# A change to a kernel

A Trainium2 kernel in raw Bass. Each change is traced through the code before it is run; then its result is given, and at the end why.

## The inputs

From the reference program:

~~~python
kernel_name = 'mk_xattn_ffn_d1_seqx_r8_17efa5'
~~~

The reference program's inputs, by name, type and shape:

~~~text
x: float32 [32, 64, 512]
ctx_4096: float32 [32, 64, 512]
L0_xattn_Wq: float32 [64, 64]
L0_xattn_bq: float32 [64]
L0_xattn_Wk: float32 [64, 64]
L0_xattn_bk: float32 [64]
L0_xattn_Wv: float32 [64, 64]
L0_xattn_bv: float32 [64]
L0_xattn_Wo: float32 [64, 64]
L0_xattn_bo: float32 [64]
L0_ffn_qweight: int32 [64, 512]
L0_ffn_qzeros: int32 [4, 64]
L0_ffn_scales: float16 [4, 512]
L0_ffn_g_idx: int32 [512]
L0_ffn_bias: float16 [512]
~~~

## The kernel

This version passes the check below. Parts that the changes do not touch are left out, as marked.

~~~python
from contextlib import ExitStack
import concourse.bass as bass
from concourse import mybir
F32 = mybir.dt.float32
BF16 = mybir.dt.bfloat16
F16 = mybir.dt.float16
I32 = mybir.dt.int32
ALU = mybir.AluOpType
ACT = mybir.ActivationFunctionType
AX = mybir.AxisListType
P = 128
B, C, T = 32, 64, 512
H, WIN = 8, 16
HD = C // H
PAIRS = 2
NB = 2 * PAIRS
STEPS = B // NB
QB = 16
KB = 32
NU = T // QB
LEFT = WIN // 2
TP = (NU - 1) * QB + KB
OCT = 8
NQ = NU // 4
SLOTS = 8
GROUPS, IN_F, OUT_F = 4, 512, 512
NIB = 8
KC = IN_F // P
EPS = 1e-5
MASKED = -1e30
T_LAG, AV_LAG = 4, 5
S_BANKS = 3
LEVELS = 5
LAST_ON_BANK = {0: 6, 1: 7, 2: 5}
class Step:
    def __init__(self, i, k):
        self.i, self.k = i, k
        self.par = k % 2
    def after(self, per, event=0):
        return self.i * (2 * per) + (self.k * per + event + 1)
    def before(self, per):
        return self.i * (2 * per) + self.k * per
    def shift(self, d):
        return Step(self.i, self.k + d)
def run_steps(eng, step):
    step(Step(0, 0), False, True, True)
    step(Step(0, 1), True, True, True)
    with eng.Fori(0, (STEPS - 4) // 2) as i:
        step(Step(i, 2), True, True, True)
        step(Step(i, 3), True, True, True)
    step(Step(0, STEPS - 2), True, True, True)
    step(Step(0, STEPS - 1), True, True, False)
    step(Step(0, STEPS), True, False, False)
def build(nc, x, ctx_in, wq, bq, wk, bk, wv, bv, wo, bo, qweight, qzeros, scales, g_idx, bias, out):
    x_v = x.rearrange("(n q b) c t -> n (b c) q t", q=PAIRS, b=2)
    ctx_v = ctx_in.rearrange("(n q b) c t -> n (b c) q t", q=PAIRS, b=2)
    out_v = out.rearrange("(n q b) c t -> n (b c) q t", q=PAIRS, b=2)
    with ExitStack() as es:
        def sb(name, shape, dt=F32):
            return es.enter_context(nc.sbuf_tensor(name, shape, dt))
        def ps(name):
            return es.enter_context(nc.psum_tensor(name, [P, 512], F32))
        def sem(name):
            return es.enter_context(nc.semaphore(name))
        x_sb = sb("x_sb", [P, PAIRS, T])
# ... lines 66 to 77 left out
        v_parts = sb("v_parts", [P, 2, 2 * NU * KB], F16)
        v_diag = sb("v_diag", [P, 2 * 2, NU, NB, KB], F16)
        row_max = sb("row_max", [P, S_BANKS, 16], BF16)
        probs = sb("probs", [P, NU // OCT, OCT, NB, KB])
        tree = sb("tree", [P, 16, 30])
        row_sum = sb("row_sum", [P, 2, 16])
# ... lines 84 to 115 left out
        head_of_col = sb("head_of_col", [P, 4])
        batch_of_row = sb("batch_of_row", [P, NB])
        w_ffn = sb("w_ffn", [P, KC, OUT_F], F16)
        scratch = v_diag[:, :, :, :, :].rearrange("p a u b c -> p (a u b c)")
# ... lines 120 to 122 left out
        def carve(at, n, dt):
            size = {I32: 2, F32: 2, F16: 1}[dt]
            return scratch[:, at:at + n * size].bitcast(dt)
        part_i = carve(0, 4, I32)
        part_f = carve(8, 4, F32)
# ... lines 128 to 179 left out
        v_main = sem("v_main")
        v_rest = sem("v_rest")
        v_diag_ready = sem("v_diag_ready")
        scored = sem("scored")
        maxed = sem("maxed")
# ... lines 185 to 191 left out
        p_rest = sem("p_rest")
        valued = sem("valued")
        owned = sem("owned")
        att_ready = sem("att_ready")
# ... lines 196 to 199 left out
        x2_rest = sem("x2_rest")
        ft_done = sem("ft_done")
        ft_out = sem("ft_out")
        ff_done = sem("ff_done")
        ff_out = sem("ff_out")
        ffb_ready = sem("ffb_ready")
        out_ready = sem("out_ready")
        N_LOADS = 2 * (2 + 2 + 4) + 6 + 2 * NB + 1 + KC + 3
        def x_row(at, view):
            if isinstance(at.i, int):
                return view[2 * at.i + at.k]
            return view[bass.ds(at.i * 2 + at.k, 1), :, :, :].rearrange("n p q t -> (n p) q t")
        def bank_of_probs(k):
            return probs[:, k // 2, :, k % 2:NB:2, :]
        block = es.enter_context(nc.Block())
        @block.sync
        def _(sp):
            def load(at):
                if at.k > 0:
                    sp.wait_ge(xn_ready, at.before(2))
                sp.dma_start(x_sb[:, :, :], x_row(at, x_v)).then_inc(x_in, 16)
                if at.k > 0:
                    sp.wait_ge(k_done, at.before(2))
                    sp.wait_ge(v_done, at.before(2))
                sp.dma_start(c_sb[:, :, :], x_row(at, ctx_v)).then_inc(c_in, 16)
            def load_residual(at):
                sp.wait_ge(x1_ready, at.before(2))
                sp.dma_start(xr_sb[:, :, :], x_row(at, x_v)).then_inc(xr_in, 16)
            def store(at):
                for pr in range(PAIRS):
                    sp.wait_ge(out_ready, at.after(2, pr))
                    sp.dma_start(x_row(at, out_v)[:, pr, :], x1[:, pr, :]).then_inc(stored[pr], 16)
# ... lines 232 to 244 left out
            for b in range(2):
# ... lines 246 to 248 left out
                sp.dma_start(bo_sb[r, :], bo.unsqueeze(1)).then_inc(setup_loaded, 16)
            for b in range(NB):
                for half in range(2):
                    sp.dma_start(bv_sb[b * 32:b * 32 + 32, half:half + 1],
# ... lines 253 to 262 left out
            load_residual(Step(0, 0))
            with sp.Fori(0, (STEPS - 4) // 2) as i:
                for k in (3, 4):
                    load(Step(i, k))
                    load_residual(Step(i, k - 2))
                    store(Step(i, k - 3))
            load(Step(0, STEPS - 1))
            load_residual(Step(0, STEPS - 3))
            store(Step(0, STEPS - 4))
            load_residual(Step(0, STEPS - 2))
            store(Step(0, STEPS - 3))
            load_residual(Step(0, STEPS - 1))
            store(Step(0, STEPS - 2))
            store(Step(0, STEPS - 1))
            for pr in range(PAIRS):
                sp.wait_ge(stored[pr], 16 * STEPS)
        @block.gpsimd
        def _(pool):
# ... lines 281 to 289 left out
            def root(at, mv, var_done, rs, rs_done):
                pool.wait_ge(var_done, at.after(2, 1))
                pool.tensor_tensor(rs[:, :], mv[:, :, 1], eps[:, :], ALU.add).then_inc(rs_done, 1)
                pool.wait_ge(rs_done, at.after(2, 0))
                pool.tensor_tensor(rs[:, :], rs[:, :], minus_half[:, :], ALU.pow).then_inc(rs_done, 1)
            def rest_of_pair(at, pr):
                pool.wait_ge(q_out, at.after(2, pr))
                if pr == 0:
                    pool.wait_ge(q_diag_ready, at.before(1))
                pool.tensor_tensor(q_parts[:, 1, pr, :], q32[:, :], q_parts[:, 0, pr, :],
                                   ALU.subtract).then_inc(q_rest, 1)
                pool.wait_ge(k_out, at.after(2, pr))
                real = slice(LEFT, LEFT + T)
                pool.tensor_tensor(k_parts[at.par][:, 1, pr, real], k32[:, :],
                                   k_parts[at.par][:, 0, pr, real], ALU.subtract).then_inc(k_rest, 1)
            def rest_of_v(at):
                pool.wait_ge(v_main, at.after(1))
                pool.tensor_tensor(v_parts[:, 1, :], vt32[:, :], v_parts[:, 0, :],
                                   ALU.subtract).then_inc(v_rest, 1)
            def sum_rows(at, k):
                pool.wait_ge(exped, at.after(8, k))
                src, width, lo = bank_of_probs(k), KB // 2, 0
                for level in range(LEVELS):
                    a, b = src[..., 0:width], src[..., width:2 * width]
                    if level:
                        pool.wait_ge(summing, at.after(8 * LEVELS, LEVELS * k + level - 1))
                    if level == LEVELS - 1:
                        if at.k > 0 or k >= 2:
                            pool.wait_ge(inverted, at.before(8) + k - 1)
                        dst = row_sum[:, k % 2, :].unsqueeze(2)
                    else:
                        dst = tree[:, :, lo:lo + width]
                        src = dst
                    if level == 0:
                        dst = dst.rearrange("p (u q) w -> p u q w", q=PAIRS)
                    pool.tensor_tensor(dst, a, b, ALU.add).then_inc(summing, 1)
                    lo += width
                    width //= 2
            def normalise(at, k):
                pool.wait_ge(inverted, at.after(8, k))
                src = bank_of_probs(k)
                inv = inv_sum[:, k % 2, :].rearrange("p (u q) -> p u q", q=PAIRS)
                pool.tensor_tensor(src, src, inv.unsqueeze(3).broadcast_to([P, OCT, PAIRS, KB]),
                                   ALU.mult).then_inc(normed, 1)
            def step(at, prev, cur, nxt):
                for s in range(SLOTS):
                    if s >= 1 and cur:
                        sum_rows(at, s - 1)
                    if s == 0 and prev:
                        sum_rows(at.shift(-1), 7)
                    if s >= 2 and cur:
                        normalise(at, s - 2)
                    if s < 2 and prev:
                        normalise(at.shift(-1), s + 6)
                    if nxt and s == 0:
                        root(at.shift(1), mean_var, x_var, rstd, x_rstd)
                    if prev and s == 5:
                        root(at.shift(-1), mean_var2, x1_var, rstd2, x1_rstd)
                    if nxt and s == 3:
                        rest_of_pair(at.shift(1), 0)
                    if nxt and s == 4:
                        rest_of_pair(at.shift(1), 1)
                    if nxt and s == 6:
                        rest_of_v(at.shift(1))
            root(Step(0, 0), mean_var, x_var, rstd, x_rstd)
            rest_of_pair(Step(0, 0), 0)
            rest_of_pair(Step(0, 0), 1)
            rest_of_v(Step(0, 0))
            run_steps(pool, step)
        @block.scalar
        def _(act):
            act.wait_ge(setup_loaded, 16 * N_LOADS)
            def q_and_k_out(at, pr):
                act.wait_ge(q_done, at.after(2, pr))
                if not (at.k == 0 and pr == 0):
                    act.wait_ge(q_rest, at.before(2) + pr)
                if not at.k == 0 and pr == 0:
                    act.wait_ge(q_diag_ready, at.before(1))
                act.activation(q32[:, :], ps_m[0][:, :], ACT.Identity, bias=bq_sb[:, 0:1])
                act.activation(q_parts[:, 0, pr, :], ps_m[0][:, :], ACT.Identity,
                               bias=bq_sb[:, 0:1]).then_inc(q_out, 1)
                act.wait_ge(k_done, at.after(2, pr))
                if not (at.k == 0 and pr == 0):
                    act.wait_ge(k_rest, at.before(2) + pr)
                act.activation(k32[:, :], ps_m[1][:, :], ACT.Identity, bias=bk_sb[:, 0:1])
                act.activation(k_parts[at.par][:, 0, pr, LEFT:LEFT + T], ps_m[1][:, :], ACT.Identity,
                               bias=bk_sb[:, 0:1]).then_inc(k_out, 1)
            def v_half_out(at, half):
                act.wait_ge(v_done, at.after(2, half))
                act.wait_ge(vt_ready, at.before(2))
                act.activation(v32[:, half, LEFT:LEFT + T], ps_m[half][:, :], ACT.Identity,
                               bias=bv_sb[:, half:half + 1]).then_inc(v_out, 1)
            def main_of_v(at):
                act.wait_ge(vt_ready, at.after(2, 1))
                act.wait_ge(v_diag_ready, at.before(2))
                act.activation(v_parts[:, 0, :], vt32[:, :], ACT.Copy).then_inc(v_main, 1)
            def exp_bank(at, k):
                act.wait_ge(shifted, at.after(8, k))
                if at.k > 0:
                    act.wait_ge(turned, at.shift(-1).after(8, 2 * (k // 2) + 1))
                act.activation(bank_of_probs(k),
                               ps_s[k % S_BANKS][:, :].rearrange("p (u q w) -> p u q w", q=PAIRS, w=KB),
                               ACT.Exp, scale=float(HD) ** -0.5).then_inc(exped, 1)
            def main_of_probs(at, q):
                act.wait_ge(turned, at.after(8, q))
                if at.k > 0 or q >= 2:
                    act.wait_ge(valued, at.before(8) + q - 1)
                act.activation(pt[:, q % 2, 0, :, :],
                               ps_t[q % 2][:, :].rearrange("p (u c) -> p u c", c=P), ACT.Copy).then_inc(p_main, 1)
            def main_of_x2(at, pr):
                act.wait_ge(x2_ready, at.after(2, pr))
                act.wait_ge(ft_done, at.before(2) + pr)
                act.activation(x2_parts[:, pr, 0, :], x2[:, pr, :], ACT.Copy).then_inc(x2_main, 1)
            def x2_turned_out(at, pr):
                act.wait_ge(ft_done, at.after(2, pr))
                act.wait_ge(ff_done, at.before(2) + pr)
                act.activation(x2t[:, pr, :], ps_m[pr][:, :].bitcast(F16), ACT.Copy).then_inc(ft_out, 1)
            def ffn_out(at, pr):
                act.wait_ge(ff_done, at.after(2, pr))
                act.wait_ge(ffb_ready, at.before(2) + pr)
                act.activation(ff16[:, :], ps_m[pr][:, :], ACT.Copy).then_inc(ff_out, 1)
            def step(at, prev, cur, nxt):
                for s in range(SLOTS):
                    if s >= 1 and cur:
                        exp_bank(at, s - 1)
                    if s == 0 and prev:
                        exp_bank(at.shift(-1), 7)
                    if nxt and s in (2, 3):
                        q_and_k_out(at.shift(1), s - 2)
                    if s >= T_LAG and cur:
                        main_of_probs(at, s - T_LAG)
                    if s < T_LAG and prev:
                        main_of_probs(at.shift(-1), s + SLOTS - T_LAG)
                    if nxt and s == 4:
                        v_half_out(at.shift(1), 0)
                        v_half_out(at.shift(1), 1)
                    if nxt and s == 6:
                        main_of_v(at.shift(1))
                    if prev and s == 6:
                        main_of_x2(at.shift(-1), 0)
                        main_of_x2(at.shift(-1), 1)
                    if prev and s == 7:
                        for pr in range(PAIRS):
                            x2_turned_out(at.shift(-1), pr)
                        for pr in range(PAIRS):
                            ffn_out(at.shift(-1), pr)
            q_and_k_out(Step(0, 0), 0)
            q_and_k_out(Step(0, 0), 1)
            v_half_out(Step(0, 0), 0)
            v_half_out(Step(0, 0), 1)
            main_of_v(Step(0, 0))
            run_steps(act, step)
        @block.vector
        def _(dve):
            done = [0]
            def in_order(instruction):
                done[0] += 1
                instruction.then_inc(consts, 1)
                dve.wait_ge(consts, done[0])
            for par in range(2):
                in_order(dve.memset(k_parts[par][:, :, :, :], 0.0))
            in_order(dve.memset(v32[:, :, :], 0.0))
            dve.wait_ge(iotas, 3)
            in_order(dve.tensor_scalar(part_i[:, 1:2], part_i[:, 0:1], 63, None, ALU.bitwise_and))
            in_order(dve.tensor_scalar(part_i[:, 2:3], part_i[:, 1:2], 3, None, ALU.logical_shift_right))
            in_order(dve.tensor_scalar(part_i[:, 3:4], part_i[:, 0:1], 5, None, ALU.logical_shift_right))
            in_order(dve.tensor_scalar(shift_i[:, 0:1], part_i[:, 0:1], 7, 2, ALU.bitwise_and,
                                       ALU.logical_shift_left))
# ... lines 458 to 461 left out
            in_order(dve.tensor_copy(t_f[:, :], t_i[:, :]))
            in_order(dve.tensor_scalar(ident[:, :], col_f[:, :], part_f[:, 0:1], None, ALU.is_equal))
            in_order(dve.tensor_scalar(minus_ident[:, :], ident[:, :], -1.0, None, ALU.mult))
            in_order(dve.tensor_copy(ident16[:, :], ident[:, :]))
            in_order(dve.tensor_scalar(row_pick[:, :], t_f[:, :], part_f[:, 1:2], None, ALU.is_equal))
            in_order(dve.tensor_scalar(head_of_row[:, :], col_f[:, 0:H], part_f[:, 2:3], None, ALU.is_equal))
            in_order(dve.tensor_scalar(batch_of_row[:, :], col_f[:, 0:NB], part_f[:, 3:4], None, ALU.is_equal))
            in_order(dve.tensor_scalar(t_f[:, 0:KB], col_f[:, 0:KB], part_f[:, 1:2], None, ALU.subtract))
            in_order(dve.tensor_scalar(lo_f[:, :], t_f[:, 0:KB], 0.0, MASKED, ALU.is_lt, ALU.mult))
            in_order(dve.tensor_scalar(hi_f[:, :], t_f[:, 0:KB], float(WIN - 1), MASKED, ALU.is_gt, ALU.mult))
            in_order(dve.tensor_tensor(lo_f[:, :], lo_f[:, :], hi_f[:, :], ALU.add))
            in_order(dve.tensor_copy(window[:, :, :], lo_f[:, :].unsqueeze(1).broadcast_to([P, 16, KB])))
            in_order(dve.tensor_copy(part_f[:, 0:1], shift_i[:, 1:2]))
            in_order(dve.tensor_scalar(head_of_col[:, :], col_f[:, 0:4], part_f[:, 0:1], None, ALU.is_equal))
            dve.wait_ge(setup_loaded, 16 * N_LOADS)
            in_order(dve.tensor_copy(part_f[:, 0:1], part_i[:, 0:1]))
# ... lines 478 to 486 left out
            in_order(dve.tensor_scalar(g, g, 0.0, float(GROUPS - 1), ALU.max, ALU.min))
            in_order(dve.tensor_scalar(hot_h[0:GROUPS, :], g, part_f[0:GROUPS, 0:1], None, ALU.is_equal))
            hot_at = done[0]
            in_order(dve.tensor_tensor(nib_i[:, :], word_i[:, :],
                                       shift_i[:, 0:1].broadcast_to([P, KC * OUT_F]),
                                       ALU.logical_shift_right))
            in_order(dve.tensor_scalar(nib_i[:, :], nib_i[:, :], 15, None, ALU.bitwise_and))
            in_order(dve.tensor_copy(nib_f[:, :], nib_i[:, :]))
            for c in range(KC):
# ... lines 496 to 505 left out
            assert hot_at == HOT_AT, hot_at
            def moments(at, src, st, stats_done, mv, var_done):
                for pr in range(PAIRS):
                    dve.bn_stats(st[:, pr, :], src[:, pr, :]).then_inc(stats_done, 1)
                dve.wait_ge(stats_done, at.after(2, 1))
                dve.memset(gate[:, :], 0.0)
                for pr in range(PAIRS):
                    dve.bn_aggr(mv[:, pr, :], st[:, pr, :]).then_inc(var_done, 1)
            def normed_rows(at, src, dst, mv, rs, ready):
                for pr in range(PAIRS):
                    dve.tensor_scalar(dst[:, pr, :], src[:, pr, :], mv[:, pr, 0:1], rs[:, pr:pr + 1],
                                      ALU.subtract, ALU.mult).then_inc(ready, 1)
            def moments_x(at):
                dve.wait_ge(x_in, at.before(16) + 16)
                moments(at, x_sb, stats, x_stats, mean_var, x_var)
            def norm_x(at):
                dve.wait_ge(x_rstd, at.after(2, 1))
                dve.wait_ge(q_done, at.before(2))
                normed_rows(at, x_sb, xn, mean_var, rstd, xn_ready)
            def q_diagonals(at, heads):
                if heads[0] == 0:
                    dve.wait_ge(q_rest, at.after(2, 1))
                    if at.k >= 2:
                        dve.wait_ge(scored, at.shift(-1).before(8))
                src = q_parts[:, :, :, :].rearrange("p a q t -> p (a q t)").rearrange("p (u t) -> p u t", t=QB)
                for h in heads:
                    op = dve.tensor_scalar(q_diag[at.par][:, :, h, :], src, head_of_row[:, h:h + 1], None, ALU.mult)
                if heads[-1] == H - 1:
                    op.then_inc(q_diag_ready, 1)
            def turn_v(at, half):
                dve.wait_ge(v_out, at.after(2, half))
                if half == 0:
                    dve.wait_ge(v_rest, at.before(1))
                keys = v32[:, half, :]
                src = bass.AP(keys.tensor, keys.offset, [keys.ap[0], [QB, NU], [1, KB]])
                dst = vt32[:, half * NU * KB:(half + 1) * NU * KB].rearrange("p (u c) -> p u c", c=KB)
                dve.transpose(dst, src).then_inc(vt_ready, 1)
            def v_diagonals(at, part):
                dve.wait_ge(v_rest, at.after(1))
                dve.wait_ge(valued, at.before(8) - (4 if part == 0 and at.k else 0))
                blocks = slice(part * NU // 2, (part + 1) * NU // 2)
                src = v_parts[:, :, :].rearrange("p a (f u c) -> p (a f) u c", f=2, c=KB)[:, :, blocks, :]
                for b in range(NB):
                    op = dve.tensor_scalar(v_diag[:, :, blocks, b, :], src, batch_of_row[:, b:b + 1], None, ALU.mult)
                op.then_inc(v_diag_ready, 1)
            def maxima(at, k):
                dve.wait_ge(scored, at.after(8, k))
                dve.tensor_reduce(row_max[:, k % S_BANKS, :],
                                  ps_s[k % S_BANKS][:, :].rearrange("p (c w) -> p c w", w=KB),
                                  AX.X, ALU.max).then_inc(maxed, 1)
            def invert(at, k):
                dve.wait_ge(summing, at.after(8 * LEVELS, LEVELS * k + LEVELS - 1))
                if at.k > 0 or k >= 2:
                    dve.wait_ge(normed, at.before(8) + k - 1)
                dve.reciprocal(inv_sum[:, k % 2, :], row_sum[:, k % 2, :]).then_inc(inverted, 1)
            def rest_of_probs(at, q):
                dve.wait_ge(p_main, at.after(8, q))
                dve.tensor_tensor(pt[:, q % 2, 1, :, :], ps_t[q % 2][:, :].rearrange("p (u c) -> p u c", c=P),
                                  pt[:, q % 2, 0, :, :], ALU.subtract).then_inc(p_rest, 1)
            def own_heads(at, q):
                dve.wait_ge(valued, at.after(8, q))
                if at.k > 0 or q > 0:
                    dve.wait_ge(att_ready, at.before(8) + q)
                mask = head_of_col[:, :].unsqueeze(1).unsqueeze(3).broadcast_to([P, 8, 4, QB])
                dve.tensor_tensor(own[:, :].rearrange("p (a h t) -> p a h t", h=4, t=QB),
                                  ps_o[:, :].rearrange("p (a h t) -> p a h t", h=4, t=QB),
                                  mask, ALU.mult).then_inc(owned, 1)
                dve.wait_ge(owned, at.after(8, q))
                if q == 0:
                    dve.wait_ge(wo_done, at.before(2))
                dve.tensor_reduce(att[:, q, :, :].rearrange("p f (u t) -> p (f u) t", t=QB),
                                  own[:, :].rearrange("p (a h t) -> p a t h", h=4, t=QB),
                                  AX.X, ALU.add).then_inc(att_ready, 1)
            def residual(at):
                dve.wait_ge(xr_in, at.before(16) + 16)
                for pr in range(PAIRS):
                    dve.wait_ge(wo_done, at.after(2, pr))
                    dve.wait_ge(stored[pr], at.before(16))
                    dve.scalar_tensor_tensor(x1[:, pr, :], ps_m[pr][:, :], bo_sb[:, 0:1], xr_sb[:, pr, :],
                                             ALU.add, ALU.add).then_inc(x1_ready, 1)
            def moments_x1(at):
                dve.wait_ge(x1_ready, at.after(2, 1))
                moments(at, x1, stats2, x1_stats, mean_var2, x1_var)
            def norm_x1(at):
                dve.wait_ge(x1_rstd, at.after(2, 1))
                normed_rows(at, x1, x2, mean_var2, rstd2, x2_ready)
            def rest_of_x2(at, pr):
                dve.wait_ge(x2_main, at.after(2, pr))
                dve.wait_ge(x2_ready, at.after(2, pr))
                dve.tensor_tensor(x2_parts[:, pr, 1, :], x2[:, pr, :], x2_parts[:, pr, 0, :],
                                  ALU.subtract).then_inc(x2_rest, 1)
            def outputs(at, pr):
                dve.wait_ge(ff_out, at.after(2, pr))
                dve.wait_ge(out_ready, at.before(2) + pr)
                dve.tensor_tensor(ffb[:, :], ff16[:, :], bias_sb[:, :], ALU.add).then_inc(ffb_ready, 1)
                dve.wait_ge(ffb_ready, at.after(2, pr))
                dve.tensor_tensor(x1[:, pr, :], x1[:, pr, :], ffb[:, :], ALU.add).then_inc(out_ready, 1)
            def step(at, prev, cur, nxt):
                for s in range(SLOTS):
                    if cur:
                        maxima(at, s)
                    if s >= 2 and cur:
                        invert(at, s - 2)
                    if s < 2 and prev:
                        invert(at.shift(-1), s + 6)
                    if nxt and s == 0:
                        moments_x(at.shift(1))
                    if s >= T_LAG and cur:
                        rest_of_probs(at, s - T_LAG)
                    if s < T_LAG and prev:
                        rest_of_probs(at.shift(-1), s + SLOTS - T_LAG)
                    if s >= AV_LAG and cur:
                        own_heads(at, s - AV_LAG)
                    if s < AV_LAG and prev:
                        own_heads(at.shift(-1), s + SLOTS - AV_LAG)
                    if nxt and s == 0:
                        norm_x(at.shift(1))
                    if nxt and s == 4:
                        q_diagonals(at.shift(1), range(0, 3))
                    if nxt and s == 5:
                        turn_v(at.shift(1), 0)
                        turn_v(at.shift(1), 1)
                        q_diagonals(at.shift(1), range(3, 6))
                    if nxt and s == 6:
                        q_diagonals(at.shift(1), range(6, H))
                    if cur and s in (2, 5):
                        v_diagonals(at, s // 4)
                    if prev and s == 5:
                        residual(at.shift(-1))
                        moments_x1(at.shift(-1))
                    if prev and s == 6:
                        norm_x1(at.shift(-1))
                        rest_of_x2(at.shift(-1), 0)
                        rest_of_x2(at.shift(-1), 1)
                    if prev and s == 7:
                        outputs(at.shift(-1), 0)
                        outputs(at.shift(-1), 1)
            first = Step(0, 0)
            moments_x(first)
            norm_x(first)
            turn_v(first, 0)
            turn_v(first, 1)
            q_diagonals(first, range(H))
            run_steps(dve, step)
        @block.tensor
        def _(pe):
            pe.wait_ge(consts, HOT_AT)
            for c in range(KC):
                hot = hot_h[0:GROUPS, c * P:(c + 1) * P]
                if c:
                    pe.wait_ge(consts, HOT_AT + 3 + 2 * (c - 1) + 1)
                pe.matmul(ps_t[0][:, :], hot, z_h[0:GROUPS, :], start=True, stop=True).then_inc(setup_pe, 1)
                if c:
                    pe.wait_ge(consts, HOT_AT + 3 + 2 * (c - 1) + 2)
                pe.matmul(ps_t[1][:, :], hot, s_h[0:GROUPS, :], start=True, stop=True).then_inc(setup_pe, 1)
            pe.wait_ge(setup_loaded, 16 * N_LOADS)
            for n, tile in enumerate((wq_in, wk_in, wv_in)):
                last = pe.transpose(ps_m[0][:, n * P:(n + 1) * P], tile[:, :], ident[:, :])
            last.then_inc(setup_pe, 1)
            for n in range(4):
                last = pe.transpose(ps_m[1][:, n * P:(n + 1) * P], wo_in[:, n, :], ident[:, :])
            last.then_inc(setup_pe, 1)
            pe.wait_ge(wt_copied, 4)
            def project_q_k(at, pr):
                pe.wait_ge(xn_ready, at.after(2, pr))
                if pr == 0 and at.k > 0:
                    pe.wait_ge(v_out, at.before(2))
                    if at.k > 2:
                        pe.wait_ge(ff_out, at.shift(-2).before(2))
                if pr == 1:
                    pe.wait_ge(q_out, at.after(2, 0))
                pe.matmul(ps_m[0][:, :], wq_t[:, :], xn[:, pr, :], start=True, stop=True).then_inc(q_done, 1)
                if pr == 0:
                    pe.wait_ge(c_in, at.before(16) + 16)
                if pr == 1:
                    pe.wait_ge(k_out, at.after(2, 0))
                pe.matmul(ps_m[1][:, :], wk_t[:, :], c_sb[:, pr, :],
                          start=True, stop=True).then_inc(k_done, 1)
            def project_v(at, half):
                pe.wait_ge(k_out if half else q_out, at.after(2, 1))
                for pr in range(PAIRS):
                    last = pe.matmul(ps_m[half][pr * 64:pr * 64 + 64, :], wv_t[:, half * 64:half * 64 + 64],
                                     c_sb[:, pr, :], start=True, stop=True)
                last.then_inc(v_done, 1)
            def scores(at, k):
                octet, side = k // 2, k % 2
                bank = ps_s[k % S_BANKS]
                if k == 0:
                    pe.wait_ge(q_diag_ready, at.after(1))
                    pe.wait_ge(k_rest, at.after(2, 1))
                if k >= S_BANKS:
                    pe.wait_ge(exped, at.after(8, k - S_BANKS))
                elif at.k > 0:
                    pe.wait_ge(exped, at.shift(-1).after(8, LAST_ON_BANK[k]))
                rows = slice(side * 64, side * 64 + 64)
                pe.matmul(bank[:, :], row_pick[rows, :],
                          window[rows, :, :].rearrange("p c w -> p (c w)"),
                          start=True, stop=False, skip_group_check=True)
                for u in range(OCT):
                    for pr in range(PAIRS):
                        blk = octet * OCT + u
                        cell = (u * PAIRS + pr) * KB
                        for qp, kp in ((0, 0), (0, 1), (1, 0)):
                            last = pe.matmul(bank[:, cell:cell + KB],
                                             q_diag[at.par][rows, (qp * PAIRS + pr) * NU + blk, :, :]
                                             .rearrange("p h t -> p (h t)"),
                                             k_parts[at.par][rows, kp, pr, blk * QB:blk * QB + KB],
                                             start=False, stop=False, skip_group_check=True)
                last.then_inc(scored, 1)
            def shift_scores(at, k):
                pe.wait_ge(maxed, at.after(8, k))
                pe.matmul(ps_s[k % S_BANKS][:, :].rearrange("p (c w) -> p c w", w=KB), minus_ident[:, :],
                          row_max[:, k % S_BANKS, :].unsqueeze(2).broadcast_to([P, 16, KB]),
                          start=False, stop=True, skip_group_check=True).then_inc(shifted, 1)
            def turn_probs(at, q):
                pe.wait_ge(normed, at.after(8, 2 * (q // 2) + 1))
                if at.k > 0 or q >= 2:
                    pe.wait_ge(p_rest, at.before(8) + q - 1)
                for j in range(4):
                    last = pe.transpose(ps_t[q % 2][:, j * P:(j + 1) * P],
                                        probs[:, q // 2, 4 * (q % 2) + j, :, :].rearrange("p b w -> p (b w)"),
                                        ident[:, :])
                last.then_inc(turned, 1)
            def values(at, q):
                if q in (0, NQ // 2):
                    pe.wait_ge(v_diag_ready, at.after(2, q // (NQ // 2)))
                pe.wait_ge(p_rest, at.after(8, q))
                if at.k > 0 or q > 0:
                    pe.wait_ge(owned, at.before(8) + q)
                for half in range(2):
                    for j in range(4):
                        cell = (half * 4 + j) * 64
                        terms = ((0, 0), (0, 1), (1, 0))
                        for n, (vp, pp) in enumerate(terms):
                            last = pe.matmul(ps_o[:, cell:cell + 64],
                                             v_diag[:, vp * 2 + half, 4 * q + j, :, :]
                                             .rearrange("p b c -> p (b c)"),
                                             pt[:, q % 2, pp, j, half * 64:half * 64 + 64],
                                             start=n == 0, stop=n == len(terms) - 1)
                last.then_inc(valued, 1)
            def project_out(at, nxt):
                pe.wait_ge(att_ready, at.after(8, NQ - 1))
                if nxt:
                    pe.wait_ge(v_out, at.shift(2).after(2, 1))
                else:
                    pe.wait_ge(ff_out, at.before(2))
                for pr in range(PAIRS):
                    for half in range(2):
                        last = pe.matmul(ps_m[pr][:, :], wo_t[:, 2 * pr + half, :],
                                         att[:, :, half, :], start=half == 0, stop=half == 1)
                    last.then_inc(wo_done, 1)
            def turn_x2(at, pr):
                pe.wait_ge(x2_rest, at.after(2, pr))
                for part in range(2):
                    for c in range(KC):
                        n = part * KC + c
                        last = pe.transpose(ps_m[pr][:, :].bitcast(F16)[:, n * P:(n + 1) * P],
                                            x2_parts[:, pr, part, c * P:(c + 1) * P], ident16[:, :])
                last.then_inc(ft_done, 1)
            def feed_forward(at, pr):
                pe.wait_ge(ft_out, at.after(2, pr))
                for n in range(2 * KC):
                    last = pe.matmul(ps_m[pr][:, :], x2t[:, pr, n * P:(n + 1) * P], w_ffn[:, n % KC, :],
                                     start=n == 0, stop=n == 2 * KC - 1)
                last.then_inc(ff_done, 1)
            def step(at, prev, cur, nxt):
                for s in range(SLOTS):
                    if cur:
                        scores(at, s)
                    if s >= 1 and cur:
                        shift_scores(at, s - 1)
                    if s == 0 and prev:
                        shift_scores(at.shift(-1), 7)
                    if s >= T_LAG and cur:
                        turn_probs(at, s - T_LAG)
                    if s < T_LAG and prev:
                        turn_probs(at.shift(-1), s + SLOTS - T_LAG)
                    if prev and s == 5:
                        project_out(at.shift(-1), nxt)
                    if s >= AV_LAG and cur:
                        values(at, s - AV_LAG)
                    if s < AV_LAG and prev:
                        values(at.shift(-1), s + SLOTS - AV_LAG)
                    if nxt and s in (1, 2):
                        project_q_k(at.shift(1), s - 1)
                    if nxt and s == 3:
                        project_v(at.shift(1), 0)
                        project_v(at.shift(1), 1)
                    if prev and s == 7:
                        turn_x2(at.shift(-1), 0)
                        turn_x2(at.shift(-1), 1)
                        feed_forward(at.shift(-1), 0)
                        feed_forward(at.shift(-1), 1)
            first = Step(0, 0)
            project_q_k(first, 0)
            project_q_k(first, 1)
            project_v(first, 0)
            project_v(first, 1)
            run_steps(pe, step)
HOT_AT = 3 + 21 + 1 + NIB + 1 + 5
_INS = ['x', 'ctx_4096', 'L0_xattn_Wq', 'L0_xattn_bq', 'L0_xattn_Wk', 'L0_xattn_bk', 'L0_xattn_Wv', 'L0_xattn_bv',
        'L0_xattn_Wo', 'L0_xattn_bo', 'L0_ffn_qweight', 'L0_ffn_qzeros', 'L0_ffn_scales', 'L0_ffn_g_idx',
        'L0_ffn_bias']
def kernel(**inputs):
    import numpy as _np
    import concourse.bacc as _bacc
    from concourse import mybir as _mybir
    from concourse.bass_utils import run_bass_kernel_spmd as _run
    nc = _bacc.Bacc("TRN2", target_bir_lowering=False, num_devices=1)
    arrays, args = {}, []
    for name in _INS:
        a = _np.ascontiguousarray(inputs[name])
        arrays[f"in_{name}"] = a
        args.append(nc.dram_tensor(f"in_{name}", a.shape, _mybir.dt.from_np(a.dtype), kind="ExternalInput").ap())
    result = nc.dram_tensor("result", (B, C, T), F32, kind="ExternalOutput").ap()
    build(nc, *args, result)
    r = _run(nc, [arrays], core_ids=[0])
    return r.results[0]["result"]
~~~

## The check

Each version is built for the chip and then run in the instruction-level simulator with its race detector on. The run must end, and the outputs must be finite and agree with the reference within bounds. A version can fail by a data race, a semaphore race, a deadlock, NaN or inf, wrong values, a read of memory that it has not written, or a refusal by the build. The simulator fills memory that was never written with NaN and refuses most reads of bytes that still belong to an earlier tile.

## Change 1, to the kernel above

~~~diff
--- before.py
+++ after.py
@@ -28,7 +28,7 @@
 KC = IN_F // P
 EPS = 1e-5
 MASKED = -1e30
-T_LAG, AV_LAG = 4, 5
+T_LAG, AV_LAG, OWN_LAG = 3, 4, 5
 S_BANKS = 3
 LEVELS = 5
 LAST_ON_BANK = {0: 6, 1: 7, 2: 5}
@@ -43,14 +43,19 @@
     def shift(self, d):
         return Step(self.i, self.k + d)
 def run_steps(eng, step):
-    step(Step(0, 0), False, True, True)
-    step(Step(0, 1), True, True, True)
+    step(Step(0, 0), False, False, True, True)
+    step(Step(0, 1), False, True, True, True)
     with eng.Fori(0, (STEPS - 4) // 2) as i:
-        step(Step(i, 2), True, True, True)
-        step(Step(i, 3), True, True, True)
-    step(Step(0, STEPS - 2), True, True, True)
-    step(Step(0, STEPS - 1), True, True, False)
-    step(Step(0, STEPS), True, False, False)
+        step(Step(i, 2), True, True, True, True)
+        step(Step(i, 3), True, True, True, True)
+    step(Step(0, STEPS - 2), True, True, True, True)
+    step(Step(0, STEPS - 1), True, True, True, False)
+    step(Step(0, STEPS), True, True, False, False)
+    step(Step(0, STEPS + 1), True, False, False, False)
+def lagged(s, lag, cur, done, at):
+    if s >= lag:
+        return [(at, s - lag)] if cur else []
+    return [(at.shift(-1), s - lag + SLOTS)] if done else []
 def build(nc, x, ctx_in, wq, bq, wk, bk, wv, bv, wo, bo, qweight, qzeros, scales, g_idx, bias, out):
     x_v = x.rearrange("(n q b) c t -> n (b c) q t", q=PAIRS, b=2)
     ctx_v = ctx_in.rearrange("(n q b) c t -> n (b c) q t", q=PAIRS, b=2)
@@ -331,24 +336,17 @@
                 inv = inv_sum[:, k % 2, :].rearrange("p (u q) -> p u q", q=PAIRS)
                 pool.tensor_tensor(src, src, inv.unsqueeze(3).broadcast_to([P, OCT, PAIRS, KB]),
                                    ALU.mult).then_inc(normed, 1)
-            def step(at, prev, cur, nxt):
+            def step(at, done2, done, cur, nxt):
                 for s in range(SLOTS):
-                    if s >= 1 and cur:
-                        sum_rows(at, s - 1)
-                    if s == 0 and prev:
-                        sum_rows(at.shift(-1), 7)
-                    if s >= 2 and cur:
-                        normalise(at, s - 2)
-                    if s < 2 and prev:
-                        normalise(at.shift(-1), s + 6)
+                    for st, k in lagged(s, 1, cur, done, at):
+                        sum_rows(st, k)
+                        normalise(st, k)
                     if nxt and s == 0:
                         root(at.shift(1), mean_var, x_var, rstd, x_rstd)
-                    if prev and s == 5:
+                    if nxt and s in (3, 4):
+                        rest_of_pair(at.shift(1), s - 3)
+                    if done and s == 5:
                         root(at.shift(-1), mean_var2, x1_var, rstd2, x1_rstd)
-                    if nxt and s == 3:
-                        rest_of_pair(at.shift(1), 0)
-                    if nxt and s == 4:
-                        rest_of_pair(at.shift(1), 1)
                     if nxt and s == 6:
                         rest_of_v(at.shift(1))
             root(Step(0, 0), mean_var, x_var, rstd, x_rstd)
@@ -398,41 +396,39 @@
                                ps_t[q % 2][:, :].rearrange("p (u c) -> p u c", c=P), ACT.Copy).then_inc(p_main, 1)
             def main_of_x2(at, pr):
                 act.wait_ge(x2_ready, at.after(2, pr))
-                act.wait_ge(ft_done, at.before(2) + pr)
+                if at.k > 0:
+                    act.wait_ge(ft_done, at.shift(-1).after(2, pr))
                 act.activation(x2_parts[:, pr, 0, :], x2[:, pr, :], ACT.Copy).then_inc(x2_main, 1)
             def x2_turned_out(at, pr):
                 act.wait_ge(ft_done, at.after(2, pr))
-                act.wait_ge(ff_done, at.before(2) + pr)
+                if at.k > 0:
+                    act.wait_ge(ff_done, at.shift(-1).after(2, pr))
                 act.activation(x2t[:, pr, :], ps_m[pr][:, :].bitcast(F16), ACT.Copy).then_inc(ft_out, 1)
             def ffn_out(at, pr):
                 act.wait_ge(ff_done, at.after(2, pr))
                 act.wait_ge(ffb_ready, at.before(2) + pr)
                 act.activation(ff16[:, :], ps_m[pr][:, :], ACT.Copy).then_inc(ff_out, 1)
-            def step(at, prev, cur, nxt):
+            def step(at, done2, done, cur, nxt):
                 for s in range(SLOTS):
-                    if s >= 1 and cur:
-                        exp_bank(at, s - 1)
-                    if s == 0 and prev:
-                        exp_bank(at.shift(-1), 7)
+                    if done2 and s in (0, 1):
+                        ffn_out(at.shift(-2), s)
                     if nxt and s in (2, 3):
                         q_and_k_out(at.shift(1), s - 2)
-                    if s >= T_LAG and cur:
-                        main_of_probs(at, s - T_LAG)
-                    if s < T_LAG and prev:
-                        main_of_probs(at.shift(-1), s + SLOTS - T_LAG)
                     if nxt and s == 4:
                         v_half_out(at.shift(1), 0)
                         v_half_out(at.shift(1), 1)
                     if nxt and s == 6:
                         main_of_v(at.shift(1))
-                    if prev and s == 6:
+                    if done and s == 6:
                         main_of_x2(at.shift(-1), 0)
                         main_of_x2(at.shift(-1), 1)
-                    if prev and s == 7:
-                        for pr in range(PAIRS):
-                            x2_turned_out(at.shift(-1), pr)
-                        for pr in range(PAIRS):
-                            ffn_out(at.shift(-1), pr)
+                    if done and s == 7:
+                        x2_turned_out(at.shift(-1), 0)
+                        x2_turned_out(at.shift(-1), 1)
+                    if cur:
+                        exp_bank(at, s)
+                    for st, q in lagged(s, T_LAG, cur, done, at):
+                        main_of_probs(st, q)
             q_and_k_out(Step(0, 0), 0)
             q_and_k_out(Step(0, 0), 1)
             v_half_out(Step(0, 0), 0)
@@ -540,14 +536,16 @@
                 src = bass.AP(keys.tensor, keys.offset, [keys.ap[0], [QB, NU], [1, KB]])
                 dst = vt32[:, half * NU * KB:(half + 1) * NU * KB].rearrange("p (u c) -> p u c", c=KB)
                 dve.transpose(dst, src).then_inc(vt_ready, 1)
-            def v_diagonals(at, part):
-                dve.wait_ge(v_rest, at.after(1))
-                dve.wait_ge(valued, at.before(8) - (4 if part == 0 and at.k else 0))
+            def v_diagonals(at, part, batches):
+                if batches[0] == 0:
+                    dve.wait_ge(v_rest, at.after(1))
+                    dve.wait_ge(valued, at.before(8) - (4 if part == 0 and at.k else 0))
                 blocks = slice(part * NU // 2, (part + 1) * NU // 2)
                 src = v_parts[:, :, :].rearrange("p a (f u c) -> p (a f) u c", f=2, c=KB)[:, :, blocks, :]
-                for b in range(NB):
+                for b in batches:
                     op = dve.tensor_scalar(v_diag[:, :, blocks, b, :], src, batch_of_row[:, b:b + 1], None, ALU.mult)
-                op.then_inc(v_diag_ready, 1)
+                if batches[-1] == NB - 1:
+                    op.then_inc(v_diag_ready, 1)
             def maxima(at, k):
                 dve.wait_ge(scored, at.after(8, k))
                 dve.tensor_reduce(row_max[:, k % S_BANKS, :],
@@ -600,46 +598,36 @@
                 dve.tensor_tensor(ffb[:, :], ff16[:, :], bias_sb[:, :], ALU.add).then_inc(ffb_ready, 1)
                 dve.wait_ge(ffb_ready, at.after(2, pr))
                 dve.tensor_tensor(x1[:, pr, :], x1[:, pr, :], ffb[:, :], ALU.add).then_inc(out_ready, 1)
-            def step(at, prev, cur, nxt):
+            def step(at, done2, done, cur, nxt):
                 for s in range(SLOTS):
+                    if nxt and s == 0:
+                        moments_x(at.shift(1))
+                    for st, q in lagged(s, AV_LAG, cur, done, at):
+                        rest_of_probs(st, q)
+                    for st, q in lagged(s, OWN_LAG, cur, done, at):
+                        own_heads(st, q)
                     if cur:
                         maxima(at, s)
-                    if s >= 2 and cur:
-                        invert(at, s - 2)
-                    if s < 2 and prev:
-                        invert(at.shift(-1), s + 6)
-                    if nxt and s == 0:
-                        moments_x(at.shift(1))
-                    if s >= T_LAG and cur:
-                        rest_of_probs(at, s - T_LAG)
-                    if s < T_LAG and prev:
-                        rest_of_probs(at.shift(-1), s + SLOTS - T_LAG)
-                    if s >= AV_LAG and cur:
-                        own_heads(at, s - AV_LAG)
-                    if s < AV_LAG and prev:
-                        own_heads(at.shift(-1), s + SLOTS - AV_LAG)
+                    for st, k in lagged(s, 1, cur, done, at):
+                        invert(st, k)
+                    if done2 and s in (0, 1):
+                        outputs(at.shift(-2), s)
                     if nxt and s == 0:
                         norm_x(at.shift(1))
-                    if nxt and s == 4:
-                        q_diagonals(at.shift(1), range(0, 3))
+                    if cur and s in (1, 2, 4):
+                        v_diagonals(at, s // 4, {1: range(0, 2), 2: range(2, NB), 4: range(NB)}[s])
+                    if done and s == 5:
+                        residual(at.shift(-1))
+                        moments_x1(at.shift(-1))
                     if nxt and s == 5:
                         turn_v(at.shift(1), 0)
                         turn_v(at.shift(1), 1)
-                        q_diagonals(at.shift(1), range(3, 6))
-                    if nxt and s == 6:
-                        q_diagonals(at.shift(1), range(6, H))
-                    if cur and s in (2, 5):
-                        v_diagonals(at, s // 4)
-                    if prev and s == 5:
-                        residual(at.shift(-1))
-                        moments_x1(at.shift(-1))
-                    if prev and s == 6:
+                    if done and s == 6:
                         norm_x1(at.shift(-1))
                         rest_of_x2(at.shift(-1), 0)
                         rest_of_x2(at.shift(-1), 1)
-                    if prev and s == 7:
-                        outputs(at.shift(-1), 0)
-                        outputs(at.shift(-1), 1)
+                    if nxt and s >= 5:
+                        q_diagonals(at.shift(1), {5: range(0, 2), 6: range(2, 5), 7: range(5, H)}[s])
             first = Step(0, 0)
             moments_x(first)
             norm_x(first)
@@ -768,34 +756,28 @@
                     last = pe.matmul(ps_m[pr][:, :], x2t[:, pr, n * P:(n + 1) * P], w_ffn[:, n % KC, :],
                                      start=n == 0, stop=n == 2 * KC - 1)
                 last.then_inc(ff_done, 1)
-            def step(at, prev, cur, nxt):
+            def step(at, done2, done, cur, nxt):
                 for s in range(SLOTS):
                     if cur:
                         scores(at, s)
-                    if s >= 1 and cur:
-                        shift_scores(at, s - 1)
-                    if s == 0 and prev:
-                        shift_scores(at.shift(-1), 7)
-                    if s >= T_LAG and cur:
-                        turn_probs(at, s - T_LAG)
-                    if s < T_LAG and prev:
-                        turn_probs(at.shift(-1), s + SLOTS - T_LAG)
-                    if prev and s == 5:
-                        project_out(at.shift(-1), nxt)
-                    if s >= AV_LAG and cur:
-                        values(at, s - AV_LAG)
-                    if s < AV_LAG and prev:
-                        values(at.shift(-1), s + SLOTS - AV_LAG)
-                    if nxt and s in (1, 2):
-                        project_q_k(at.shift(1), s - 1)
-                    if nxt and s == 3:
+                    for st, q in lagged(s, AV_LAG, cur, done, at):
+                        values(st, q)
+                    if done2 and s in (0, 1):
+                        feed_forward(at.shift(-2), s)
+                    if nxt and s in (2, 3):
+                        project_q_k(at.shift(1), s - 2)
+                    if nxt and s == 4:
                         project_v(at.shift(1), 0)
                         project_v(at.shift(1), 1)
-                    if prev and s == 7:
+                    if done and s == 5:
+                        project_out(at.shift(-1), nxt)
+                    if done and s == 7:
                         turn_x2(at.shift(-1), 0)
                         turn_x2(at.shift(-1), 1)
-                        feed_forward(at.shift(-1), 0)
-                        feed_forward(at.shift(-1), 1)
+                    if cur:
+                        shift_scores(at, s)
+                    for st, q in lagged(s, T_LAG, cur, done, at):
+                        turn_probs(st, q)
             first = Step(0, 0)
             project_q_k(first, 0)
             project_q_k(first, 1)
~~~

### Trace

1. The diff in order.
- Constants: `T_LAG, AV_LAG, OWN_LAG = 3, 4, 5`.
- `run_steps`: passes `done2, done, cur, nxt` and adds step 9. `lagged` picks (step, index).
- Pool: `sum_rows(k)` and `normalise(k)` both at lag 1 (probs, tree, row_sum, inv_sum).
- ACT waits: `main_of_x2` and `x2_turned_out` wait on ft_done and ff_done of the previous step.
- ACT order: `ffn_out` goes to slots 0, 1 two steps later. `exp_bank(s)` runs in slot s, after the other work except `main_of_probs`, which follows it.
- DVE: `v_diagonals` is split over slots 1, 2 and 4. `outputs` goes to slots 0, 1 of at+2. `invert` has lag 1, `rest_of_probs` 4, `own_heads` 5. q_diagonals run in slots 5 to 7.
- PE: `feed_forward` in slots 0, 1 (ps_m), projections in slots 2, 3, 4, `shift_scores(s)` late in slot s, `turn_probs` lag 3, `values` lag 4.

2. Index coverage. STEPS = 8. The calls have n = 0, 1, then 2i+2 and 2i+3 for i = 0, 1 (n = 2..5), then 6, 7, 8, 9. `done2` is true for n = 2..9, so feed-forwards run for 0..7. `done` is true for n = 1..8. Lag 3 at n = 7 gives q 0..4 in slots 3..7; n = 8 slots 0..2 give 5..7. Every index occurs once, in order. In the loop `at.shift(-2)` of `Step(i, 2)` has k = 0 while being step 2i; `ffn_out`, `outputs` and `feed_forward` contain no test on `at.k`. The functions with such tests get `shift(-1)`, k = 1 or 2. Counts stay correct.

3. Could slot s deadlock in the softmax chain? PE: `scores(s)` waits for exped(s-3), or the previous step's 6, 7, 5, all in earlier ACT slots. DVE `maxima(s)` follows `rest_of_probs(s-4)`, whose p_main comes from ACT slot s-1, and `own_heads(s-5)`, whose valued comes from PE slot s-1. PE `values(s-4)` needs p_rest(s-4) and owned(s-5), both ahead of maxima. Then `shift_scores(s)` and `exp_bank(s)` follow. Pool in slot s+1 sums k = s, DVE inverts it after maxima(s+1), pool normalises. The invert waits for normed(k-2) only. No cycle.

4. `turn_probs(q)` in slot q+3 waits for normed(2*(q//2)+1). For q = 0 that is normed(1), made in pool slot 2; for q = 2 it is normed(3), pool slot 4, against PE slot 5. It also needs p_rest(q-2), DVE slot q+2. `main_of_probs(q)` needs valued(q-2), PE slot q+2. `exp_bank(at,6)` and `(at,7)` overwrite the octet behind turned(at-1,7), PE slot 2. All earlier.

5. Slot 5 is tighter. DVE `own_heads(at,0)` waits `wo_done, at.before(2)`, raised by PE `project_out(at-1)` in slot 5, placed after `values(at,1)`, which waits for owned(at,0). Is that a cycle? The multiply raises `owned` before the `wo_done` wait in program order, so values(1) starts, then project_out. Its att_ready(at-1,7) comes from DVE slot 4 (lag 5) and its v_out from ACT slot 4. The chain runs through.

6. Projections. ACT slot 3 `q_and_k_out(.,1)` waits for q_rest of pair 0, from pool slot 3 after normalise(2). That needs DVE invert(2), slot 3 after maxima(3), and scores(3) needs exped(0). Nothing there depends on exp(3). PE slot 4 `project_v` needs q_out and k_out of pair 1 from the head of ACT slot 3. `v_half_out` then precedes exp(4). k_parts of the same parity was last read by scores(at-1); ACT passed `shifted(at-1,7)` in exp_bank(at-1,7), earlier on its own queue.

7. ps_m ownership with feed_forward late. `turn_x2(at-1)` in slot 7 follows x2_rest, hence both residual reads. `feed_forward` waits `ft_out, at.after(2, pr)`, so ACT has read that bank. `project_q_k(at+1,0)` waits `ff_out, at.shift(-2).before(2)`: for at+1 = 3 that is Step 1, value 2, both halves of step 0. For 4 it is value 4, steps 0 and 1. For at+1 of 1 or 2 no feed_forward precedes it. Without `nxt`, project_out(6) waits ff_out 12 (steps 0..5, produced in n = 7 slots 0, 1) and project_out(7) waits 14, produced in n = 8. Both banks are free before each write.

8. The rewritten waits. `main_of_x2` at n, pr waits ft_done 2(n-1)+pr+1: for n = 1, pr 1 that is 2, the last reader of `x2_parts[:, 1]`. `x2_turned_out` for n = 1, pr 0 waits ff_done 1, from feed_forward(0,0), run in n = 2 slot 0, while the copy is in n = 2 slot 7. The old count would have asked for the current pair; the new one asks only for the last reader of the same slice. ff16 is guarded by ffb_ready before(2)+pr: half 1 waits for half 0's add, which DVE issues in slot 0.

9. Is slot 6 circular, since main_of_x2 sits ahead of exp_bank(6)? x2_ready needs DVE invert(5), hence pool sum_rows(5) on exped(5), and maxima(6) on scores(6), which needs exped(3). The root comes from pool slot 5, after x1_var of DVE slot 5. None needs exped(6). Slot 7: turn_x2 needs x2_rest of slot 6 and precedes shift(7); ACT copies, then exponentiates. Closed.

10. SP queue. store(n-3) now finishes only after outputs in step n-1. residual(at-1) in step at, slot 5, needs load_residual(at-1), issued before store(at-2), and stored(at-2), whose outputs are slots 0, 1 of step at. load(at+2) is behind that store but is needed in step at+1. Tail: store(4), load_residual(6), store(5), load_residual(7) line up with steps 6, 7, 8. x1 of at-2 survives until outputs, since residual(at-1) is later on DVE and waits `stored[pr]`. In n = 9 the last outputs feed store(7).

11. v_diagonals. Slot 1 has batches 0, 1 with the waits v_rest and valued 8n-4: values(at-1, 0..3) have read blocks 0..15. Slot 2 has batches 2, 3 and raises v_diag_ready to 2n+1; by the Trainium skill's ScalarE/VectorE queues page text (PSUM, Engine vs sequencer instructions), VectorE is strict FIFO, so the earlier two ops precede the signal. Slot 4, part 1, waits for valued 8n, PE slot 3. values(at,0) is slot 4, after slot 2. main_of_v(at+1), slot 6, waits v_diag_ready for both parts. The scratch aliased there was last used in setup; some of those lines are left out, but v_rest already follows the projections behind wt_copied.

12. Pool in-place `normalise(k)` right after `sum_rows(k)`: it waits inverted(k), which follows summing of all five levels, so its reads of probs and the tree are complete. row_sum and inv_sum alternate by k % 2 with waits on k-2. q_diagonals in slots 5..7 wait for q_rest (pool slot 4) and, from at+1 ≥ 2, scored 8*at, so the same-parity readers are finished; the signal comes on the last range(5, H).

13. No fault found. The riskiest new access is feed_forward's delayed use of ps_m between turn_x2 and the next projection; `pe.wait_ge(ff_out, at.shift(-2).before(2))` closes it, with the relaxed ff_done wait second. The forecast is a pass; the residual risk is a wait cycle in the dense slot order.

Verdict before the run: it passes the check (chance of passing: 88 in 100).

### Result

The version passed the check.

## Why change 1 passed

A near version deadlocked:

~~~text
DeadlockException: Deadlock detected!
simulate(): machine quiescent with 10 timeline(s) still parked — deadlock:
  Core 0: DVE waits for ACT, ACT waits for PE, PE waits for DVE.
  The program has branches, so an instruction said to be still to come may never run.
  Core 0: DVE is stuck at I-2163 (EventSemaphore, just before kernel.py:591): x2_main (Sem148) is 1 and must be >= 2. ACT I-1312 (Activation, kernel.py:400) would add 1, but ACT is stuck at it; 10 more instructions would add to it.
[cut]
~~~

From that version to this one:

~~~diff
--- before.py
+++ after.py
@@ -397,9 +397,11 @@
             def main_of_x2(at, pr):
                 act.wait_ge(x2_ready, at.after(2, pr))
-                act.wait_ge(ft_done, at.before(2) + pr)
+                if at.k > 0:
+                    act.wait_ge(ft_done, at.shift(-1).after(2, pr))
                 act.activation(x2_parts[:, pr, 0, :], x2[:, pr, :], ACT.Copy).then_inc(x2_main, 1)
             def x2_turned_out(at, pr):
                 act.wait_ge(ft_done, at.after(2, pr))
-                act.wait_ge(ff_done, at.before(2) + pr)
+                if at.k > 0:
+                    act.wait_ge(ff_done, at.shift(-1).after(2, pr))
                 act.activation(x2t[:, pr, :], ps_m[pr][:, :].bitcast(F16), ACT.Copy).then_inc(ft_out, 1)
             def ffn_out(at, pr):
@@ -657,6 +659,4 @@
                 if pr == 0 and at.k > 0:
                     pe.wait_ge(v_out, at.before(2))
-                    if at.k > 1:
-                        pe.wait_ge(ft_out, at.shift(-2).before(2)) if at.k > 2 else None
                     if at.k > 2:
                         pe.wait_ge(ff_out, at.shift(-2).before(2))
~~~

The place most easily broken is the x2 copy in slot 6 of the second step call, where step 0's x2 is handled. `values` now has lag 4, so in slot 7 PE issues `values(st, 3)` before `turn_x2`, and it waits for `p_rest` of index 3, which DVE raises in slot 7.

The near version kept `act.wait_ge(ft_done, at.before(2) + pr)`. For step 0, pair 1 that asks for `ft_done` 1, which is `turn_x2(0)` of the same step. PE had to pass `values(st, 3)` first. DVE was in slot 6 at `dve.wait_ge(x2_main, at.after(2, pr))`. The message shows this: `x2_main` 1 must be 2, and DVE, ACT and PE wait in a ring. PE's exact wait is not printed, so `p_rest` is likely.

The passing line is `ft_done, at.shift(-1).after(2, pr)`, skipped at `at.k` 0. It asks only for the last reader of the same slice `x2_parts[:, pr, ...]`. The `ff_done` wait had the same shape: for step 0, pair 1 it would need `feed_forward` of pair 0 in the next slot, slot 0 of the following step call, behind `values(st, 4)`, whose `p_main` ACT issues after that copy (not run). The removed `ft_out` wait in `project_q_k` plays no part: the `ff_out` wait below it, with the same count, already implies it.

The kernel before the change had the old line too. It was safe there because the `values` call ahead of `turn_x2` in slot 7 was `values(st, 2)`, whose `p_rest` DVE raised in slot 6 before `rest_of_x2`. The rule, a ring of waits, comes from the code and the message.

On a chip. No chip run of this version is shown, and a pass in the simulator leaves that open.

The trace in hindsight. The forecast was right. Step 8 decided it, by checking that the new waits name the last reader of each slice, but it never traced why the old wait would close a ring, and step 13 ranks `ff_out` on ps_m first.

Step 8: "The old count would have asked for the current pair". It asked for the previous step's pair 1 at pr 0, and the current step's pair 0 at pr 1.

Step 2: "The functions with such tests get shift(-1)". `exp_bank` and `v_diagonals` get `at`, and `project_q_k` gets `shift(1)`.

Step 3: "The invert waits for normed(k-2) only". It also waits for `summing`.

Step 11 on scratch rests on left-out setup lines. The pass settles step 13's doubt about a wait cycle, in the simulator.

To carry over. When stages of a software pipeline move between slots, recheck each buffer-free wait of the form `before(2) + pr` on a buffer with one slice per pair: for pair 1 it demands the same step's pair 0, which a reordered consumer may only reach after the waiting engine moves on.
